# A change to a kernel

A Trainium2 kernel in raw Bass. Each change is traced through the code before it is run; then its result is given, and at the end why.

## The inputs

From the reference program:

~~~python
kernel_name = 'mk_sandwich_d1_jaxref_r4_a225a8'
_drawn_inputs = setup_inputs
def setup_inputs(seed: int=0):
    np.random.seed(seed)
    _w = jnp.asarray
    def _L0_attn_setup():
        import jax, jax.numpy as jnp
        import numpy as np
        import math
        B, N, D, H = (8, 1024, 256, 16)
        DH = D // H
        key = jax.random.key(seed)
        k1, k2, k3, k4 = jax.random.split(key, 4)
        s = 1.0 / math.sqrt(D)
        return {'x': jax.random.normal(k1, (B, N, D), dtype=jnp.float32), 'Wqk': jax.random.normal(k2, (D, D), dtype=jnp.float32) * s, 'Wv': jax.random.normal(k3, (D, D), dtype=jnp.float32) * s, 'Wo': jax.random.normal(k4, (D, D), dtype=jnp.float32) * s, 'tau': jnp.ones((H, 1, 1), dtype=jnp.float32)}
    _L0_attn_in = _L0_attn_setup()
    def _L0_ffn_setup():
        import jax, jax.numpy as jnp
        import numpy as np
        import math
        D_MODEL = 256
        D_FF = 1024
        NUM_EXPERTS = 8
        NUM_SHARED = 1
        E_ROUTED = NUM_EXPERTS - NUM_SHARED
        TOP_K = 2
        CAP_FACTOR = 1.25
        B, S = (4, 512)
        T = B * S
        CAPACITY = math.ceil(CAP_FACTOR * T * TOP_K / E_ROUTED)
        SHARED_SCALE = 1.0
        def _layernorm(x, g, b, eps=1e-05):
            mu = jnp.mean(x, axis=-1, keepdims=True)
            var = jnp.mean((x - mu) ** 2, axis=-1, keepdims=True)
            return (x - mu) * jax.lax.rsqrt(var + eps) * g + b
        key = jax.random.key(seed)
        ks = jax.random.split(key, 10)
        s = 0.02
        return {'x': jax.random.normal(ks[0], (B, S, D_MODEL), dtype=jnp.float32), 'ln_g': jnp.ones((D_MODEL,), jnp.float32), 'ln_b': jnp.zeros((D_MODEL,), jnp.float32), 'Wr': jax.random.normal(ks[1], (D_MODEL, E_ROUTED), jnp.float32) * s, 'W1': jax.random.normal(ks[2], (E_ROUTED, D_MODEL, D_FF), jnp.float32) * s, 'W3': jax.random.normal(ks[3], (E_ROUTED, D_MODEL, D_FF), jnp.float32) * s, 'W2': jax.random.normal(ks[4], (E_ROUTED, D_FF, D_MODEL), jnp.float32) * s, 'W1s': jax.random.normal(ks[5], (D_MODEL, D_FF), jnp.float32) * s, 'W3s': jax.random.normal(ks[6], (D_MODEL, D_FF), jnp.float32) * s, 'W2s': jax.random.normal(ks[7], (D_FF, D_MODEL), jnp.float32) * s}
    _L0_ffn_in = _L0_ffn_setup()
    _d = {'L0_attn_x': _L0_attn_in['x'], 'L0_attn_Wqk': _L0_attn_in['Wqk'], 'L0_attn_Wv': _L0_attn_in['Wv'], 'L0_attn_Wo': _L0_attn_in['Wo'], 'L0_attn_tau': _L0_attn_in['tau'], 'L0_ffn_ln_g': _L0_ffn_in['ln_g'], 'L0_ffn_ln_b': _L0_ffn_in['ln_b'], 'L0_ffn_Wr': _L0_ffn_in['Wr'], 'L0_ffn_W1': _L0_ffn_in['W1'], 'L0_ffn_W3': _L0_ffn_in['W3'], 'L0_ffn_W2': _L0_ffn_in['W2'], 'L0_ffn_W1s': _L0_ffn_in['W1s'], 'L0_ffn_W3s': _L0_ffn_in['W3s'], 'L0_ffn_W2s': _L0_ffn_in['W2s']}
    _x0 = _d['L0_attn_x']
    _d['L0_attn_x'] = jax.random.normal(jax.random.fold_in(jax.random.key(seed), 1), (4, 2048, 256), dtype=_x0.dtype)
    del _x0
    return _d
def setup_inputs(seed=0):
    import zlib
    import numpy as np
    out = dict(_drawn_inputs(seed))
    spreads = {'L0_attn_tau': (1.0, 0.2), 'L0_ffn_ln_g': (1.0, 0.2), 'L0_ffn_ln_b': (0.0, 0.1)}
    factors = {}
    for name, (base, spread) in spreads.items():
        noise = np.random.default_rng([zlib.crc32(name.encode()), seed]).standard_normal(out[name].shape)
        drawn = base * np.exp(spread * noise) if base else spread * noise
        out[name] = jnp.asarray(drawn.astype(out[name].dtype))
    for name, factor in factors.items():
        out[name] = (out[name] * factor).astype(out[name].dtype)
    return out
~~~

## The kernel

This version passes the check below. Parts that the changes do not touch are left out, as marked.

~~~python
from contextlib import ExitStack
import numpy as np
import concourse.bass as bass
from concourse import mybir
ALU = mybir.AluOpType
ACT = mybir.ActivationFunctionType
AX = mybir.AxisListType
F32 = mybir.dt.float32
F32R = mybir.dt.float32r
BF16 = mybir.dt.bfloat16
I32 = mybir.dt.int32
U32 = mybir.dt.uint32
P = 128
EPS = 1e-5
BIG = 3.0e38
OPEN = 4
# ... lines 17 to 29 left out
def sandwich_kernel(nc, x_in, Wqk, Wv, Wo, tau, ln_g, ln_b, Wr, W1, W3, W2, W1s, W3s, W2s, x_turned, out):
    B, N, D = x_in.shape
    T = B * N
    H = tau.shape[0]
    DH = D // H
    KC = D // P
# ... lines 36 to 38 left out
    E = Wr.shape[1]
    CAP = -(-int(NOMINAL_TOKENS * TOP_K * 5) // (4 * E))
    GT = 4
    GW = GT * P
    NT = T // P
    NG = T // GW
    GB = N // GW
# ... lines 46 to 52 stand in the diff
    TOK, GAP = D, D + 1
    SENT = 2 * GT * 16
    ROOM = ST * P
# ... lines 56 to 71 left out
    NZERO = HELD * GT + SPARE
    y_zero = y_d[FIRST * GW:T + SPARE * P, :].rearrange("(t p) d -> t p d", p=P)
    with ExitStack() as ctx:
# ... lines 75 to 78 left out
        bank = [ctx.enter_context(nc.psum_tensor(f"bank{i}", [P, 512], F32)) for i in range(8)]
# ... lines 80 to 115 left out
        hr = sb("hr", [P, KC, GW])
        rowsf = sb("rows", [P, 2 * GT * UW])
        rows = rowsf[:, :].rearrange("p (s t w) -> p s t w", s=2, w=UW)
        early = sb("early", [P, GT * UW])
        ubufs = [own[:, :], rowsf[:, 0:GT * UW], rowsf[:, GT * UW:2 * GT * UW], early[:, :]]
        u = [a.rearrange("p (t w) -> p t w", w=UW) for a in ubufs]
        by_tile = lambda a: a.rearrange("p (t d) -> p t d", d=D)
        ysb = sb("ysb", [P, 2, GT, D])
        hfull = sb("hfull", [P, KC, GW])
# ... lines 125 to 129 left out
        flat4 = lambda a: a.rearrange("p t d -> p (t d)")
        flat_h = lambda a: a[:, :, :].rearrange("p k n -> p (k n)")
        stage_first = [rowsf[:, 0:GT * D], rowsf[:, GT * D:2 * GT * D], flat4(ysb[:, 0, :, :])]
        stage_later = [flat4(xin[:, 0, :, :]), flat4(xin[:, 1, :, :]), flat4(xn[:, :, :])]
        turned_at = lambda b, q: ((hfull[:, :, :], act[:, 0:KC, :])[q] if b == 0 and q < 2 else
# ... lines 135 to 146 stand in the diff
        mv = sb("mv", [P, GT, 2])
        stX = sb("stX", [P, 2, GT, 6])
# ... lines 149 to 162 left out
        gs = flat4(ln_o[:, :, :]).rearrange("p (k j) -> p k j", k=KC)
        gf, tsb = by_tile(own[:, 0:KC * D]), by_tile(own[:, KC * D:2 * KC * D])
        sS = hr[:, 0, 0:KC * P].rearrange("p (k j) -> p k j", k=KC)
        sD = hr[:, 0, KC * P:2 * KC * P].rearrange("p (k j) -> p k j", k=KC)
        sQ = hr[:, 1, 0:KC * DH]
# ... lines 168 to 273 left out
        h_out = sem("h_out")
# ... lines 275 to 290 left out
        y_sb = sem("y_sb")
# ... lines 292 to 295 left out
        t_y = [sem(f"t_y{i}") for i in range(TY)]
# ... lines 297 to 302 left out
        t_sum = sem("t_sum")
# ... lines 304 to 306 left out
        t_out = [sem(f"t_out{i}") for i in range(TY)]
        NCONST = 23
        BEHIND = 3
        def act_freed(c, m):
            return OPEN + c.n * FM + (m - 1 if m < 2 else -2 if m == 2 else m - 2)
        H_LOADS = 16 * (GB - 1)
        MA, MP, MD, MC = 8, 9, 6, 8
        PIECES = 6
        class Chunk:
            def __init__(self, n, slot, wset, widths, landed, opening, expert=None, wide=False):
                self.n, self.slot, self.wset, self.widths = n, slot, wset, widths
                self.landed, self.expert, self.w = landed, expert, sum(widths)
                self.wide = wide
                self.held = isinstance(n, int) and n >= FIRST and expert is None
                self.opening = opening
        def chunk_from(c):
            return hfull[:, :, 0:c.w]
        def chunk_h(half, c):
            return half[:, c.slot, :, 0:c.w]
        def shared_chunk(b, j, wide=False):
            c = Chunk(b * GB + j, (j + HELD) % 2, 0, [P] * GT, b * H_LOADS + 16 * j, PIECES, wide=wide)
            c.stored = b * (8 * GB) + 16 * (j // 2)
            return c
        def expert_chunk(e, part, wset):
            widths = [P] * HALF if part == 0 else [P] * (HALF - 1) + [LASTW]
            c = Chunk(e * 2 + (FIRST + part), part, wset, widths, e * (16 * HALF) + 16 * HALF,
                      e * PIECES + 2 * PIECES, e, True)
            c.x = e * 2 + part
            return c
        def held_chunk(h):
            return Chunk(FIRST + 2 * E + h, h % 2, 0, [P] * GT, (B - 1) * H_LOADS + 16 * (GB - HELD + h),
                         (E + 2) * PIECES, wide=True)
        def first_chunks():
            cs = [shared_chunk(n // GB, n % GB, n >= FIRST - 2) for n in range(FIRST)]
            return list(zip([None] + cs[:-1], cs, cs[1:] + [expert_chunk(0, 0, 1)]))
        def routed_chunks(eng, body):
            body(shared_chunk(B - 1, GB - HELD - 1, True), expert_chunk(0, 0, 1), expert_chunk(0, 1, 1))
# ... lines 344 to 349 left out
        def held_chunks(body, between=lambda place: None):
            seq = [expert_chunk(E - 1, 1, 1)] + [held_chunk(h) for h in range(HELD)] + [None]
            for h in range(HELD):
                body(seq[h], seq[h + 1], seq[h + 2], lambda place: between(2 * FM * h + place))
        def hurried(prev, c):
            return prev is not None and prev.expert is not None and c.expert is None
        def stored(s):
            return sum((n + HELD) % 2 == s for n in range(FIRST))
        NCH = NG + 2 * E
# ... lines 359 to 362 left out
            return (wdn_hi[wset][:, m0:m0 + FM // 2, :], wdn_lo[wset][:, m0:m0 + FM // 2, :],
                    stage[j % 3].rearrange("p (m d) -> p m d", d=D))
# ... lines 365 to 372 stand in the diff
        schedule = [[] for _ in range(BEFORE + END)]
# ... lines 374 to 380 stand in the diff
        X_FIRST_AT = (("x_stats", (8, 9, 11, 13)), ("x_norm", (10, 12, 14, 15)), ("x_gram", (10, 12, 14, 15)),
                      ("x_turned", (14, 14, 14, 15)), ("x_keep", (16, 18, 24, 26)), ("x_low", (19, 20, 34, 34)))
# ... lines 383 to 390 left out
        def put_routing(b, origin, pairs, firsts, apart):
            for pair in range(2):
                put(b, origin, pair, zip(R_NAMES, pairs[pair]))
            for q in range(GB):
                put(b, origin, q, [(f"u_send{t}", firsts[q] + apart * t) for t in range(GT)])
        for name, places in X_FIRST_AT:
            for q, at in enumerate(places):
                put(0, -BEFORE, q, [(name, at)])
        put(0, -BEFORE, 0, zip(M_STEPS, M_FIRST_AT))
        put(0, -BEFORE, 0, [("scale_taus", 25)])
        for j, at in enumerate((17, 19, 19, 29, 33, 34)):
            put(0, -BEFORE, j, [("w_first", at)])
        for j, at in enumerate((19, 24, 24, 34, 38, 38)):
            put(0, -BEFORE, j, [("w_first_low", at)])
        for j, at in ((3, 21), (4, 22), (5, 23)):
            put(0, -BEFORE, j, [("w_load", at)])
        put(0, -BEFORE, 0, [("blank_row", 24)])
        put(0, -BEFORE, 0, [("silu_ready", 38)])
        for q, places in enumerate(((-14, -13, -12, -12, -11, -10, -8, -7, -6, 1, 2),
                                    (-13, -4, 0, 0, 1, 3, 5, 7, 8, 10, 11),
                                    (-9, 6, 8, 8, 9, 11, 13, 15, 16, 18, 19),
                                    (10, 14, 16, 16, 17, 19, 21, 23, 24, 26, 27))):
# ... lines 413 to 434 stand in the diff
        LOW_BEHIND = 2
        def opens(b, q):
            return b == 0 and q == 0
        def attend(steps, place):
            for name, b, q in schedule[BEFORE + place]:
# ... lines 440 to 443 left out
        def _(sp):
            for k in range(2):
                sp.dma_start(x2[:, k, :, :], x_t[k]).then_inc(xres_in[k], 16)
            for opened in (hT_ok, g_done, o_ok, m_act, lno_ok, x2_ok, *x2_out, u_ok, ut_ps, lg_ps,
                           lg_ok, r_slot, r_read, xhi_ok, xlo_ok, xn_ok, b_ps, ht_ps, h_out, act_ok, silu_ok, alo_ok, dn_done,
                           y_sb, *y_out):
                sp.sem_inc(opened, OPEN)
            def load_piece(w, j, up, dn, stage):
                if not (isinstance(w, int) and w == 0 and j < 3):
                    sp.wait_ge(w_lo, w * PIECES + (j - 2))
# ... lines 454 to 495 left out
                sp.dma_start(out_t[b * GB + q], x2[:, q % 2, :, :]).then_inc(x2_out[q % 2], 16)
            def next_res(b, q):
                if q < 2:
                    load_res(b, q + 2)
            def store_h(b, q):
                if q > 0:
                    sp.wait_ge(hT_ok, OPEN + b * (2 * GB) + (2 * q + 2))
                    sp.sem_inc(sp_go, 1)
                    sp.dma_start(hT_d[b * GB + q], flat_h(hr)).then_inc(h_out, 16)
            def blank_row(b, q):
                sp.dma_start(blank_rows, blank).then_inc(none_in, 16)
            def w_next(b, j):
# ... lines 508 to 512 left out
            def w_load(b, j):
                load_piece(0, j, [W1s, W3s], W2s[0], stage_first)
            steps = {"x_turned": load_turned, "x_first": first_x, "x_norm": next_x, "m_dots": first_res, "u_stats": store_x2, "u_turn0": next_res,
                     "u_turn1": store_h, "blank_row": blank_row, "w_load": w_load, "w_next": w_next}
            def load_h(b, j):
                n = b * GB + j
                sp.wait_ge(h_out, OPEN + b * H_LOADS + 16 * j)
                sp.sem_inc(sp_go, 1)
                sp.wait_ge(hlo_ok, n)
                sp.sem_inc(sp_go, 1)
                if j == 1:
                    sp.wait_ge(lg_ps, OPEN + b * GB + 1)
                    sp.sem_inc(sp_go, 1)
                sp.dma_start(flat_h(hfull), hT_d[n]).then_inc(h_in, 16)
            def store_y(b, j):
                sp.wait_ge(y_sb, OPEN + b * GB + (j + 1))
                sp.sem_inc(sp_go, 1)
                k = (j + HELD) % 2
                sp.dma_start(y_t[b * GB + j], ysb[:, k, :, :]).then_inc(y_out[k], 16)
            def weight(dst, src, done):
                sp.dma_start(dst if dst is tsb else dst[:, :, :],
# ... lines 534 to 554 left out
            sp.wait_ge(const_ok, NCONST)
            for place in range(-BEFORE, 0):
                attend(steps, place)
            def shared_places(n):
                b, j = n // GB, n % GB
                for place in range(2 * FM):
                    if place == (10 if n == 0 else 2) and j < GB - 1 and n + 1 < FIRST:
                        load_h(b, j + 1)
                    if place == 2 * BEHIND + 2 and n > 0:
                        store_y(*divmod(n - 1, GB))
                    attend(steps, 2 * FM * n + place)
            for n in range(FIRST):
                shared_places(n)
            store_y(B - 1, GB - HELD - 1)
            sp.wait_ge(zero_ok, 1)
            for j in range(NZERO):
                sp.dma_start(y_zero[j], zrow).then_inc(spare_out, 16)
            with sp.Fori(0, E - 1) as e:
                for j in range(PIECES):
                    load_piece(e + 2, j, [W1[e + 1], W3[e + 1]], W2[e + 1], stage_later)
            def load_held(h):
                sp.wait_ge(hlo_ok, held_chunk(h).n)
                sp.dma_start(flat_h(hfull), hT_d[FIRST + h]).then_inc(h_in, 16)
            load_held(0)
            for j in range(PIECES):
                load_piece(E + 1, j, [W1s, W3s], W2s[0], stage_later)
            load_held(1)
# ... lines 582 to 585 left out
            sp.wait_ge(w_lo, PIECES * (E + 2))
            for k in range(2):
                sp.wait_ge(x2_out[k], OPEN + 16 * (NG // 2))
                sp.wait_ge(added[k], 16 * HALF * E)
            def load_y(g):
# ... lines 591 to 596 stand in the diff
            sp.dma_start(close_x, out_t[CLOSE]).then_inc(t_x, 16)
            for g in range(TY, NG):
                sp.wait_ge(t_out[g % TY], 16)
                sp.sem_inc(sp_go, 1)
                load_y(g)
            for h in range(2):
                sp.wait_ge(t_half, h + 1)
                sp.sem_inc(sp_go, 1)
                sp.dma_start(out_t[CLOSE][:, 2 * h:2 * h + 2, :], close_x[:, 2 * h:2 * h + 2, :]).then_inc(t_end, 16)
            for k in range(TY):
                sp.wait_ge(t_out[k], 16 * len(range(k, CLOSE, TY)))
            sp.wait_ge(t_end, 32)
        @block.gpsimd
        def _(pool):
# ... lines 611 to 675 left out
            def zero_row(b, q):
                pool.wait_ge(m_pe, b * MP + 4)
                v.memset(zrow, 0.0).then_inc(zero_ok, 1)
            steps = {"x_stats": x_rstd, "o_stats": o_rstd, "u_stats": u_rstd, "zero_row": zero_row,
                     "u_send0": u_send(0), "u_send1": u_send(1), "u_send2": u_send(2), "u_send3": u_send(3)}
            for place in range(-BEFORE, END):
                attend(steps, place)
            def gather(e, part):
# ... lines 684 to 693 left out
                else:
                    for k in range(GB):
                        pool.wait_ge(sent[k], B * SENT)
# ... lines 697 to 713 left out
            def scatter(e, part, par):
                n = e * 2 + (FIRST + part)
                pool.wait_ge(e_dst, e * 2 + (part + 1))
                pool.wait_ge(y_sb, OPEN + n + 1)
# ... lines 718 to 723 left out
                for t in range(HALF):
                    w = LASTW if part * HALF + t == ST - 1 else P
                    pool.indirect_dma_start(y_d, bass.IndirectOffsetOnAxis(ap=scur[0:w, par, part, t:t + 1], axis=0),
                                            ysb[0:w, part, t, :], None, compute_op=ALU.add
# ... lines 728 to 758 left out
            def last_sum(g):
                pool.wait_ge(t_act, g + 1)
                pool.sem_inc(pool_go, 1)
                y = last_y[g % TY]
                pool.indirect_dma_start(out_near, bass.IndirectOffsetOnAxis(ap=outidx[:, GROUP[g]:GROUP[g] + 1], axis=0),
                                        flat4(y), None, compute_op=ALU.add).then_inc(t_out[g % TY], 16)
# ... lines 765 to 767 left out
            for g in range(CLOSE):
# ... lines 769 to 776 left out
            for late in (CLOSE - 3, CLOSE - 2):
                last_sum(late)
            for h in range(2):
                last_rstd(CLOSE, slice(2 * h, 2 * h + 2), NG + h)
            last_sum(CLOSE - 1)
        @block.scalar
        def _(act_e):
            s = nc.scalar
            def x_high(b, q):
# ... lines 786 to 793 left out
            def m_step(dst, src, ready, count, func=ACT.Copy):
                def step(b, q):
                    act_e.wait_ge(ready, b * (MP if ready is m_pe else MD) + count)
# ... lines 797 to 812 left out
            def o_apply(b, q):
                act_e.wait_ge(b_nb, b * GB + (q + 1))
                act_e.wait_ge(x2_ok, OPEN + b * GB + q)
                for t in range(GT):
                    ins = s.activation(ln_o[:, t, :], bank[o_bank(b, q) + t // 2][:, (t % 2) * D:(t % 2 + 1) * D],
                                       ACT.Identity, scale=rstdB[:, t:t + 1], bias=nbiasB[:, t:t + 1])
# ... lines 819 to 821 left out
            def u_keep(k):
                def step(b, q):
                    if opens(b, q) and k == 1:
                        return
                    act_e.wait_ge(ut_ps, OPEN + b * (2 * GB) + (2 * q + k + 1))
                    act_e.wait_ge(lg_ps, OPEN + b * GB + q)
                    if b == 0 and q == 0:
                        act_e.wait_ge(vec_in, 48)
                    if q == 0:
                        act_e.wait_ge(hlo_ok, b * GB)
                    else:
                        act_e.wait_ge(h_out, OPEN + b * H_LOADS + 16 * (q - 1))
                    if opens(b, q):
                        s.activation(h_hi[:, shared_chunk(0, 0).slot, 0, :], bank[6][:, :], ACT.Identity,
                                     scale=gcol[:, 0:1], bias=bcol[:, 0:1]).then_inc(first_hi, 1)
                    s.activation((hfull if q == 0 else hr)[:, k, :], bank[6 + k][:, :], ACT.Identity,
                                 scale=gcol[:, k:k + 1], bias=bcol[:, k:k + 1]).then_inc(hT_ok, 1)
                return step
            steps = {"x_high": x_high, "x_keep": x_keep, "m_gram": m_gram,
                     "m_keep_t": m_halves(tsb, (5, 4), 2, (1, 0)),
                     "m_exp": m_step(lc[:, :, :], lc[:, :, :], m_dve, 3, ACT.Exp),
                     "m_keep_n": m_halves(tsb, (6, 5), 6, (0, 1)),
                     "m_high": m_halves(m_hi, (4, 5), 8, (0, 1)),
                     "o_apply": o_apply, "u_turn0": u_keep(0), "u_turn1": u_keep(1)}
            def prep(c, k):
                if c.expert is not None:
                    act_e.wait_ge(ht_ps, OPEN + c.x * 2 + (k + 1))
                    act_e.wait_ge(hlo_ok, c.n)
                    s.activation(hfull[:, k, 0:c.w], bank[7][:, 0:c.w], ACT.Identity,
                                 scale=gcol[:, k:k + 1], bias=bcol[:, k:k + 1]).then_inc(hf_ok, 1)
                if k == KC - 1:
                    if c.expert is not None:
                        act_e.wait_ge(hf_ok, c.x * 2 + 2)
                    elif c.held or c.n % GB:
                        act_e.wait_ge(h_in, c.landed)
                    else:
                        act_e.wait_ge(hT_ok, OPEN + c.n * 2 + 2)
                    if not (isinstance(c.n, int) and c.n == 0):
                        act_e.wait_ge(b_ps, OPEN + (c.n - 1) * FM)
                    s.activation(chunk_h(h_hi, c), chunk_from(c), ACT.Copy).then_inc(hhi_ok, 1)
            def high_piece(w, j, wset, stage):
                if j == 0:
# ... lines 864 to 866 left out
                    elif not (isinstance(w, int) and w == 0):
                        act_e.wait_ge(dn_done, OPEN + w * (2 * FM) + FM * (FIRST - 4))
# ... lines 869 to 875 left out
            def take_y(c):
                act_e.wait_ge(dn_done, OPEN + c.n * FM + FM)
                if c.expert is None:
                    if isinstance(c.n, int) and c.n >= FIRST:
                        act_e.wait_ge(added[c.slot], 16 * HALF * E)
                    else:
                        act_e.wait_ge(y_out[c.slot], OPEN + c.stored)
                    for h in range(2):
                        ins = s.activation(flat4(ysb[:, c.slot, 2 * h:2 * h + 2, :]), bank[2 + h][:, :], ACT.Copy)
                else:
                    act_e.wait_ge(y_out[c.slot], OPEN + 16 * stored(c.slot))
                    act_e.wait_ge(ysb_free[c.slot], c.expert + 1)
                    act_e.wait_ge(e_gate, c.x + 1)
                    par = 1 - c.wset
                    for t, w in enumerate(c.widths):
                        ins = s.activation(ysb[0:w, c.slot, t, :], bank[2 + t // 2][0:w, (t % 2) * D:(t % 2 + 1) * D],
                                           ACT.Copy, scale=gate[0:w, par, c.slot, t:t + 1])
# ... lines 893 to 899 stand in the diff
                    a = bank[4 if c.wide and m % 2 else 0]
                    s.activation(act[:, m % 3, 0:c.w], a[:, 0:c.w], ACT.Silu).then_inc(silu_ok, 1)
                    ending = nxt is None and m == FM - 1
# ... lines 903 to 906 left out
                    elif prev is not None:
                        high(prev, FM - 1)
                    if m in (4, 5) and nxt is not None:
                        prep(nxt, m - 4)
# ... lines 911 to 916 stand in the diff
            steps["w_first"] = lambda b, j: high_piece(0, j, 0, stage_first)
            def h_first(b, q):
                slot = shared_chunk(0, 0).slot
                act_e.wait_ge(hT_ok, OPEN + 2)
                s.activation(h_hi[:, slot, 1, :], hfull[:, 1, :], ACT.Copy).then_inc(hhi_ok, 1)
# ... lines 922 to 926 left out
            for place in range(-BEFORE, 0):
                attend(steps, place)
            steps["w_high"] = lambda b, j: high_piece(1, j, 1, stage_later)
            for prev, c, nxt in first_chunks():
                body(prev, c, nxt, lambda place: attend(steps, 2 * FM * c.n + place))
            def body_and_weights(prev, c, nxt):
                def weights(place):
                    if place in WEIGHTS_AT and c.slot == 1:
                        high_piece(c.expert + 2, WEIGHTS_AT.index(place), 1 - c.wset, stage_later)
                body(prev, c, nxt, weights)
            routed_chunks(act_e, body_and_weights)
            def last_norm(g, half):
                if half == 0:
                    act_e.wait_ge(t_nb, g + 1)
                y = last_y[g % TY]
                for t in range(2 * half, 2 * half + 2):
                    ins = s.activation(y[:, t, :], y[:, t, :], ACT.Identity,
# ... lines 944 to 946 left out
            def last_pass(place):
                for g, at in enumerate(LAST_AT):
                    for half in range(2):
                        if place == at + 3 + half:
                            last_norm(g, half)
            held_chunks(body, last_pass)
            for place in range(HELD_PLACES, HELD_PLACES + 5):
                last_pass(place)
            act_e.wait_ge(t_nb, NG)
            for t in range(GT // 2):
                ins = s.activation(last_y[CLOSE % TY][:, t, :], last_y[CLOSE % TY][:, t, :], ACT.Identity,
                                   scale=t_scale[CLOSE % SLOTS][:, t:t + 1], bias=t_bias[CLOSE % SLOTS][:, t:t + 1])
            ins.then_inc(t_act, 1)
        @block.tensor
        def _(pe):
# ... lines 962 to 966 left out
            def x_gram(b, q):
# ... lines 968 to 971 left out
                for t in range(GT):
                    if b == 0 and t < GT - 1:
                        pe.wait_ge(xn_tile, q * (GT - 1) + t + 1)
                    elif b == 0:
# ... lines 976 to 1037 left out
            def o_mix(b, q):
# ... lines 1039 to 1041 left out
                elif q > 1:
# ... lines 1043 to 1078 left out
                    ins.then_inc(ut_ps, 1)
                return step
            def u_route(b, q):
                pe.wait_ge(hT_ok, OPEN + b * (2 * GB) + (2 * q + 2))
                if b == 0 and q == 0:
                    pe.wait_ge(vec_in, 48)
                h = hfull if q == 0 else hr
                for k in range(KC):
                    for quad in range(0, P, QUAD):
                        ins = t_.matmul(bank[7][quad:quad + QUAD, 0:GT * QUAD].rearrange("p (t r) -> p t r", r=QUAD),
                                        wr[:, k, :],
                                        h[:, k, :].rearrange("p (t r) -> p t r", r=P)[:, :, quad:quad + QUAD],
                                        start=(k == 0), stop=(k == KC - 1))
# ... lines 1092 to 1114 left out
            steps = {"x_gram": x_gram, "m_turn": m_turn, "m_cross": m_cross,
# ... lines 1116 to 1127 left out
            def up(c, m, first_wide):
# ... lines 1129 to 1132 left out
                elif m == 0:
                    pe.wait_ge(hlo_ok, c.n + 1)
                    pe.wait_ge(w_lo, c.opening)
                back = 1 if c.wide and not (first_wide and m == 0) else 0
                for which, freed, full in ((0, silu_ok, a_ps), (1, act_ok, b_ps)):
                    o = bank[(4 if c.wide and m % 2 else 0) + which][:, 0:c.w]
# ... lines 1139 to 1147 left out
            def down(c, m):
                pe.wait_ge(alo_ok, OPEN + c.n * FM + (m + 1))
                if m == 0:
                    pe.wait_ge(y_sb, OPEN + c.n)
# ... lines 1152 to 1161 left out
            def body(prev, c, nxt, between=lambda place: None):
                first_wide = c.wide and prev is not None and not prev.wide
                for m in range(FM):
                    up(c, m, first_wide)
                    between(2 * m)
                    if m in (4, 5) and nxt is not None and nxt.expert is not None:
                        turn(nxt, m - 4)
                    if m >= BEHIND:
                        down(c, m - BEHIND)
                    elif hurried(prev, c):
                        if m == 0:
                            for late in range(FM - BEHIND, FM):
                                down(prev, late)
                    elif prev is not None:
                        down(prev, m + FM - BEHIND)
# ... lines 1177 to 1195 left out
            for place in range(-BEFORE, 0):
                attend(opening_steps, place)
            for prev, c, nxt in first_chunks():
                body(prev, c, nxt, lambda place: attend(steps, 2 * FM * c.n + place))
            routed_chunks(pe, body)
            held_chunks(body)
            def down_last(c):
                for h in range(2):
                    for m in range(FM - BEHIND, FM):
# ... lines 1205 to 1215 left out
            down_last(held_chunk(HELD - 1))
        @block.vector
        def _(dve):
# ... lines 1219 to 1231 left out
            def x_stats(b, q):
# ... lines 1233 to 1239 left out
                v.tensor_scalar(veX[:, q, :], mvX[:, q % 2, :, 1], EPS, None, ALU.add).then_inc(a_var, 1)
            def x_norm(b, q):
# ... lines 1242 to 1260 left out
            M_AT = {"turn": 0, "pick": 1, "logits": 3, "softmax": 6}
            M_STEPS = MC
            gflat = flat4(gf)
            def m_sum(b, q):
                ch = Chain(dve, m_chain, b * M_STEPS + M_AT["turn"])
# ... lines 1266 to 1272 left out
                v.tensor_tensor(gf[:, 1, P:D], gs[:, 1, P:D], gs[:, 1, D + P:2 * D], ALU.add)
                v.tensor_copy(gf[:, 1, 0:P], gs[:, 1, D:D + P])
                ch.step(v.tensor_tensor(gf[:, 0, :], gs[:, 0, 0:D], gs[:, 0, D:2 * D], ALU.add))
            def m_sym(b, q):
# ... lines 1277 to 1281 left out
                v.tensor_tensor(gflat, gflat, bank[6][:, :], ALU.add).then_inc(m_dve, 1)
            def m_pick(b, q):
                ch = Chain(dve, m_chain, b * M_STEPS + M_AT["pick"])
                dve.wait_ge(lg_ps, OPEN + b * GB)
                dve.wait_ge(h_out, OPEN + b * H_LOADS)
# ... lines 1287 to 1290 left out
                ch.link(v.tensor_reduce(lc[:, :, :], sS.rearrange("p k (h e) -> p k e h", e=DH), AX.X, ALU.add))
# ... lines 1292 to 1295 left out
                v.tensor_reduce(small[:, 0, :], diag, AX.X, ALU.add)
            def m_logits(b, q):
                ch = Chain(dve, m_chain, b * M_STEPS + M_AT["logits"])
# ... lines 1299 to 1310 left out
            def m_softmax(b, q):
                ch = Chain(dve, m_chain, b * M_STEPS + M_AT["softmax"])
                dve.wait_ge(m_act, OPEN + b * MA + 4)
                ch.link(v.tensor_reduce(small[:, 2, :], lc[:, :, :], AX.X, ALU.add))
# ... lines 1315 to 1326 left out
            def o_stats(b, q):
# ... lines 1328 to 1334 left out
                v.scalar_tensor_tensor(out=veB[:, :], in0=veX[:, q, :], scalar=EPS, in1=mvB[:, :, 1],
                                       op0=ALU.mult, op1=ALU.add).then_inc(b_var, 1)
# ... lines 1337 to 1340 left out
            def x_part(b, q):
# ... lines 1342 to 1344 left out
            def add_half(h):
                dve.wait_ge((lno_half, lno_ok)[h], (1, OPEN + 1)[h])
                cut = slice(2 * h, 2 * h + 2)
                v.tensor_tensor(x2[:, 0, cut, :], ln_o[:, cut, :], x2[:, 0, cut, :], ALU.add).then_inc((x2_half, x2_ok)[h], 1)
                dve.wait_ge((x2_half, x2_ok)[h], (1, OPEN + 1)[h])
            def o_add(b, q):
# ... lines 1351 to 1355 left out
                v.tensor_tensor(x2[:, q % 2, :, :], ln_o[:, :, :], x2[:, q % 2, :, :], ALU.add).then_inc(x2_ok, 1)
            def u_stats(b, q):
# ... lines 1358 to 1362 left out
                v.tensor_scalar(ve2[:, :], mv2[:, :, 1], 1.0 + EPS, EPS * EPS, ALU.mult, ALU.add).then_inc(b_var2, 1)
            def u_norm(b, q):
# ... lines 1365 to 1369 left out
                elif q in (1, 2):
                    dve.wait_ge(w_lo, PIECES)
                elif q == 0:
# ... lines 1373 to 1383 left out
            def first_keep(b, q):
                if opens(b, q):
                    dve.wait_ge(ut_ps, OPEN + 2)
                    dve.wait_ge(vec_in, 48)
                    v.tensor_scalar(hfull[:, 1, :], bank[7][:, :], gcol[:, 1:2], bcol[:, 1:2],
                                    ALU.mult, ALU.add).then_inc(hT_ok, 1)
# ... lines 1390 to 1403 left out
            def r_top(b, pair):
# ... lines 1405 to 1407 left out
                v.scalar_tensor_tensor(out=lg, in0=oh[:, :, 0, :], scalar=-BIG, in1=lg,
                                       op0=ALU.mult, op1=ALU.add).then_inc(r_top_ok, 1)
# ... lines 1410 to 1416 left out
            def u_slot(b, pair):
# ... lines 1418 to 1420 left out
                ch.link(v.tensor_tensor(place_of[:, :, :, :], counts[pair].rearrange("p (t c e) -> p t c e", c=2, e=E), over_t,
                                        ALU.add))
                ch.link(v.tensor_tensor(carry[:, :, :], carry[:, :, :], totals[pair].rearrange("p (c e) -> p c e", e=E),
                                        ALU.add))
                dve.sem_inc(r_read, 1)
            def u_place(b, pair):
                ch = Chain(dve, s_chain, (b * 2 + pair) * S_STEPS + 2)
                by_tile = lambda a: a.rearrange("p t c e -> p (t c) e")
                ch.link(v.scalar_tensor_tensor(out=by_tile(lost[:, :, :, :]), in0=by_tile(place_of[:, :, :, :]),
# ... lines 1430 to 1433 left out
                ch.link(v.scalar_tensor_tensor(out=place_of[:, :, :, :], in0=place_of[:, :, :, :], scalar=float(ROOM - 1),
                                               in1=base[:, :, :].rearrange("p (a c) e -> p a c e", a=1
                                                                           ).broadcast_to([P, 2 * GT, 2, E]),
                                               op0=ALU.min, op1=ALU.add))
                ch.link(v.tensor_tensor(place_of[:, :, :, :], place_of[:, :, :, :], lost[:, :, :, :], ALU.max))
                ch.link(v.tensor_tensor(place_of[:, :, :, :], place_of[:, :, :, :], oh[:, :, :, :], ALU.mult))
                ch.link(v.tensor_reduce(pos[:, :, :], place_of[:, :, :, :], AX.X, ALU.add))
# ... lines 1441 to 1444 left out
            steps = {"x_stats": x_stats, "x_norm": x_norm, "x_part": x_part, "x_low": x_low, "o_add": o_add,
# ... lines 1446 to 1449 left out
            def low_piece(w, j, wset, stage):
                hi, lo, src = piece(j, wset, stage)
                dve.wait_ge(w_hi, w * PIECES + (j + 1))
                v.tensor_tensor(lo, src, hi.bitcast(F32), ALU.subtract).then_inc(w_lo, 1)
            def prep(c):
                if c.expert is not None:
# ... lines 1456 to 1470 left out
            def gates(c):
# ... lines 1472 to 1475 left out
                if not (isinstance(c.expert, int) and c.expert < 2):
                    dve.wait_ge(y_sb, OPEN + c.n - 3)
                ch.link(v.tensor_scalar(gsum[:, :], ex, 1.0, None, ALU.add))
# ... lines 1479 to 1481 left out
                v.scalar_tensor_tensor(out=gate[:, par, c.slot, :], in0=gdif[:, :], scalar=1.0, in1=grec[:, :],
                                       op0=ALU.add, op1=ALU.mult).then_inc(e_gate, 1)
            def body(prev, c, nxt, between=lambda place: None):
                for m in range(FM):
                    if m == 1 and prev is not None and prev.expert is not None:
                        gates(prev)
                    dve.wait_ge(silu_ok, OPEN + c.n * FM + (m + 1))
                    dve.wait_ge(b_ps, OPEN + c.n * FM + (m + 1))
                    v.tensor_tensor(act[:, m % 3, 0:c.w], bank[(4 if c.wide and m % 2 else 0) + 1][:, 0:c.w],
                                    act[:, m % 3, 0:c.w], ALU.mult).then_inc(act_ok, 1)
                    ending = nxt is None and m == FM - 1
# ... lines 1493 to 1496 left out
                    elif prev is not None:
                        low(prev, FM - 1)
                    if m == 6 and nxt is not None:
# ... lines 1500 to 1504 left out
            def scale_taus(b, q):
                dve.wait_ge(const_ok, NCONST)
                dve.wait_ge(tau_in, 16 * HB)
                v.tensor_reduce(own16, ident[:, :].rearrange("p (h e) -> p e h", e=DH), AX.X, ALU.add)
# ... lines 1509 to 1511 left out
            def h_first(b, q):
                slot = shared_chunk(0, 0).slot
                dve.wait_ge(hT_ok, OPEN + 2)
                for k, (ready, done) in enumerate(((first_hi, first_lo), (hhi_ok, hlo_ok))):
                    dve.wait_ge(ready, 1)
                    v.tensor_tensor(h_lo[:, slot, k, :], hfull[:, k, :], h_hi[:, slot, k, :].bitcast(F32),
# ... lines 1518 to 1520 left out
            for place in range(-BEFORE, 0):
                attend(steps, place)
            def indices(b, q):
# ... lines 1524 to 1527 left out
                ch.step(v.tensor_scalar(shift[:, :], carry[:, 0, :], -1.0, float(E * ROOM), ALU.mult, ALU.add))
                ch.step(v.tensor_tensor(filled[:, :], carry[:, 0, :], carry[:, 1, :], ALU.add))
# ... lines 1530 to 1532 left out
                ch.link(v.tensor_tensor(flat(moved), flat(moved), row1[:, :], ALU.add))
                ch.link(v.tensor_tensor(toblank, blankid[:, :], flat(moved), ALU.subtract))
                ch.link(v.tensor_tensor(toblank, toblank, flat(unfilled), ALU.mult))
                ch.step(v.tensor_tensor(gidx[:, :], flat(moved), toblank, ALU.add))
                ch.settle()
                dve.sem_inc(r_idx, 1)
            steps["w_low"] = lambda b, j: low_piece(1, j, 1, stage_later)
            steps["indices"] = indices
            for prev, c, nxt in first_chunks():
                body(prev, c, nxt, lambda place: attend(steps, 2 * FM * c.n + place))
            def body_and_weights(prev, c, nxt):
                def weights(place):
                    if place - LOW_BEHIND in WEIGHTS_AT and c.slot == 1:
                        low_piece(c.expert + 2, WEIGHTS_AT.index(place - LOW_BEHIND), 1 - c.wset, stage_later)
                body(prev, c, nxt, weights)
            routed_chunks(dve, body_and_weights)
            v.tensor_scalar(outidx[:, :], tokid[:, :].rearrange("p (g t) -> p g t", t=GT)[:, :, 0], 1.0 / GT, None,
                            ALU.mult).then_inc(t_idx, 1)
# ... lines 1551 to 1560 stand in the diff
                y, mvg = last_y[g % TY], t_mv[g % SLOTS]
                ch = Chain(dve, t_chain, 2 * g)
                for t in range(GT // 2, GT):
# ... lines 1564 to 1569 left out
                v.tensor_scalar(t_ve[g % SLOTS], mvg[:, :, 1], EPS, None, ALU.add).then_inc(t_var, 1)
# ... lines 1571 to 1574 left out
            def last_pass(place):
                for g, at in enumerate(LAST_AT):
                    if place == at + 1:
                        last_moments(g)
                for g, at in enumerate(LAST_AT):
                    if place == at:
                        last_stats(g)
                for g, at in enumerate(LAST_AT):
                    if place == at + 2:
                        last_bias(g)
            held_chunks(body, last_pass)
            last_pass(HELD_PLACES)
            y, slot_of = last_y[CLOSE % TY], CLOSE % SLOTS
            ch = Chain(dve, t_chain, 2 * CLOSE)
            def close_sum(h):
                dve.wait_ge((dn_half, dn_done)[h], (1, OPEN + NCH * FM)[h])
                half = flat4(y[:, 2 * h:2 * h + 2, :])
                v.tensor_tensor(half, half, bank[2 + h][:, :], ALU.add).then_inc(t_sum, 1)
                dve.wait_ge(t_sum, HELD + h)
# ... lines 1594 to 1596 left out
            def close_moments(h):
# ... lines 1598 to 1601 left out
                v.tensor_scalar(t_ve[slot_of][:, cut], t_mv[slot_of][:, cut, 1], EPS, None, ALU.add).then_inc(t_var, 1)
            dve.wait_ge(t_y[CLOSE % TY], 16 * (CLOSE // TY + 1))
# ... lines 1604 to 1615 left out
            v.tensor_tensor(flat4(close_x[:, 0:2, :]), flat4(close_x[:, 0:2, :]), flat4(y[:, 0:2, :]),
                            ALU.add).then_inc(t_half, 1)
            dve.wait_ge(t_rstd, NG + 1)
            ch.settle()
            for t in (2, 3):
                ins = v.scalar_tensor_tensor(out=close_x[:, t, :], in0=y[:, t, :], scalar=t_scale[slot_of][:, t:t + 1],
                                             in1=close_x[:, t, :], op0=ALU.mult, op1=ALU.add)
# ... lines 1623 to 1651 left out
~~~

## The check

Each version is built for the chip and then run in the instruction-level simulator with its race detector on. The run must end, and the outputs must be finite and agree with the reference within bounds. A version can fail by a data race, a semaphore race, a deadlock, NaN or inf, wrong values, a read of memory that it has not written, or a refusal by the build. The simulator fills memory that was never written with NaN and refuses most reads of bytes that still belong to an earlier tile.

## Change 1, to the kernel above

~~~diff
--- before.py
+++ after.py
@@ -46,7 +46,7 @@
     TB = N // P
     ST = -(-CAP // P)
     LASTW = CAP - (ST - 1) * P
-    HELD = 2
+    HELD = 3
     FIRST = NG - HELD
     HALF = ST // 2
     UW = D + 2
@@ -135,12 +135,12 @@
                                   xin[:, q % 2, :, :].rearrange("p t d -> p (t d)").rearrange("p (k n) -> p k n", k=KC))
         nothing = sb("nothing", [P, 1])
         center = ysb[:, 1, 0:KC, :]
-        TY = 13
+        TY = 12
         SLOTS = 5
         last_y = [xin[:, 0, :, :], xin[:, 1, :, :], xn[:, :, :], hr[:, :, :].rearrange("p k (t d) -> p (k t) d", d=D),
                   by_tile(early[:, 0:GT * D]), wvo[:, :, :, :].rearrange("p a k d -> p (a k) d"),
                   x2[:, 0, :, :], x2[:, 1, :, :], ln_o[:, :, :], by_tile(own[:, 0:GT * D]),
-                  by_tile(rowsf[:, 0:GT * D]), ysb[:, 1, :, :],
+                  by_tile(rowsf[:, 0:GT * D]),
                   hfull[:, :, :].rearrange("p k (t d) -> p (k t) d", d=D)]
         close_x = by_tile(rowsf[:, GT * D:2 * GT * D])
         st = sb("st", [P, GT, 6])
@@ -365,8 +365,8 @@
         LAST0 = 9
         CLOSE = NG - 1
         HELD_PLACES = 2 * FM * HELD
-        LAST_AT = [LAST0 + g * (HELD_PLACES - LAST0 - 4) // (CLOSE - 1) for g in range(CLOSE)]
-        GROUP = [*range(FIRST - 2), FIRST, FIRST - 2, FIRST - 1, CLOSE]
+        LAST_AT = [LAST0 + g * (HELD_PLACES - LAST0 - 8) // (CLOSE - 1) for g in range(CLOSE)]
+        GROUP = [*range(FIRST - 2), FIRST, FIRST - 2, FIRST - 1, FIRST + 1, CLOSE]
         PLACES = 2 * FM * GB
         BEFORE = 56
         END = 2 * FM * FIRST
@@ -374,7 +374,8 @@
         def put(b, origin, q, names):
             for name, at in names:
                 schedule[BEFORE + origin + at].append((name, b, q))
-        X_STEPS = (("x_stats", 0), ("x_norm", 3), ("x_high", 4), ("x_part", 5), ("x_gram", 7))
+        X_STEPS = (("x_stats", 0), ("x_norm", 3), ("x_high", 4), ("x_part", 5))
+        GRAM_AT = (None, (9, 12, 16, 19), (7, 11, 15, 19), (7, 11, 15, 19))
         T_STEPS = (("x_turned", (13, 16, 18, 20)), ("x_keep", (16, 18, 21, 23)), ("x_low", (17, 19, 22, 24)))
         M_STEPS = ("m_gram", "m_turn", "m_cross", "m_sym", "m_times_wqk", "m_keep_t", "m_dots", "m_pick", "m_rowdiag",
                    "m_logits", "m_exp", "m_softmax", "m_times_wo", "m_keep_n", "m_times_wv", "m_high", "m_low")
@@ -413,22 +414,25 @@
             put(0, 0, q, zip(O_NAMES, places))
         put(0, 0, 0, [("h_first", -5)])
         put_routing(0, 0, ((12, 14, 17, 18, 20), (28, 29, 31, 32, 33)), (21, 29, 37, 45), 2)
-        X_AT, M_AT, MIX_AT = (None, 14, 72, 131), (None, 34, 93, 152), (None, 46, 107, 164)
+        X_AT, M_AT, MIX_AT = (None, 14, 66, 115), (None, 34, 87, 136), (None, 46, 101, 148)
         for b in range(1, B):
             put(b, X_AT[b] - 8 if b > 1 else 0, 0, [("x_first", 0)])
             for q in range(GB):
                 put(b, X_AT[b] + 4 * q, q, X_STEPS)
                 put(b, X_AT[b], q, [(name, places[q]) for name, places in T_STEPS])
+                put(b, X_AT[b], q, [("x_gram", GRAM_AT[b][q])])
             put(b, M_AT[b], 0, zip(M_STEPS, M_AT_PLACES[b]))
             for q in range(GB):
                 put(b, MIX_AT[b] + 5 * q, q, O_STEPS)
-            if b < B - 1:
+            if b == 1:
                 put_routing(b, MIX_AT[b], ((21, 21, 23, 24, 25), (32, 34, 38, 39, 40)), (27, 35, 43, 51), 2)
+            elif b == 2:
+                put_routing(b, MIX_AT[b], ((21, 21, 22, 23, 24), (31, 32, 33, 34, 35)), (26, 33, 40, 47), 2)
             else:
-                put_routing(b, MIX_AT[b], ((21, 21, 23, 24, 25), (31, 31, 33, 33, 34)), (26, 30, 35, 39), 1)
+                put_routing(b, MIX_AT[b], ((21, 21, 24, 25, 26), (31, 31, 34, 34, 35)), (27, 31, 36, 40), 1)
         for j in range(PIECES):
-            put(B - 1, 0, j, [("w_next", 157 if j < 3 else 181 + 2 * j), ("w_high", 182 + 2 * j), ("w_low", 184 + 2 * j)])
-        put(B - 1, 0, 0, [("indices", 200), ("zero_row", 170)])
+            put(B - 1, 0, j, [("w_next", 141 if j < 3 else 165 + 2 * j), ("w_high", 166 + 2 * j), ("w_low", 168 + 2 * j)])
+        put(B - 1, 0, 0, [("indices", 184), ("zero_row", 154)])
         def o_bank(b, q):
             return 2 if isinstance(b, int) and b == 0 and q == 1 else 4
         WEIGHTS_AT = (1, 3, 5, 7, 9, 11)
@@ -591,6 +595,7 @@
                 sp.dma_start(last_y[g % TY], y_t[GROUP[g]]).then_inc(t_y[g % TY], 16)
             for g in range(TY - 1):
                 load_y(g)
+            load_held(HELD - 1)
             sp.wait_ge(hlo_ok, held_chunk(HELD - 1).n + 1)
             sp.sem_inc(sp_go, 1)
             load_y(TY - 1)
@@ -893,7 +898,7 @@
                 ins.then_inc(y_sb, 1)
             def body(prev, c, nxt, between=lambda place: None):
                 for m in range(FM):
-                    if m == (1 if hurried(prev, c) else BEHIND) and prev is not None:
+                    if m == 1 and hurried(prev, c):
                         take_y(prev)
                     act_e.wait_ge(a_ps, c.n * FM + (m + 1))
                     act_e.wait_ge(alo_ok, act_freed(c, m))
@@ -911,6 +916,8 @@
                     if ending:
                         between(2 * m)
                         high(c, m)
+                    if m == BEHIND - 1 and prev is not None and not hurried(prev, c):
+                        take_y(prev)
                     between(2 * m + 1)
             act_e.wait_ge(wvT_ps, 1)
             s.activation(wvT[:, :, :].rearrange("p k d -> p (k d)"), bank[6][:, :], ACT.Copy).then_inc(wvT_ok, 1)
@@ -1551,10 +1558,11 @@
             def last_stats(g):
                 y = last_y[g % TY]
                 dve.wait_ge(t_y[g % TY], 16 * (g // TY + 1))
-                if GROUP[g] == FIRST:
-                    dve.wait_ge(y_sb, OPEN + NCH - HELD + 1)
-                    v.tensor_tensor(flat4(y), flat4(y), flat4(ysb[:, 0, :, :]), ALU.add).then_inc(t_sum, 1)
-                    dve.wait_ge(t_sum, 1)
+                if GROUP[g] in range(FIRST, CLOSE):
+                    h = GROUP[g] - FIRST
+                    dve.wait_ge(y_sb, OPEN + NCH - HELD + h + 1)
+                    v.tensor_tensor(flat4(y), flat4(y), flat4(ysb[:, h, :, :]), ALU.add).then_inc(t_sum, 1)
+                    dve.wait_ge(t_sum, h + 1)
                 for t in range(GT // 2):
                     v.bn_stats(st[:, t, :], y[:, t, :])
             def last_moments(g):
~~~

### Trace

1. Hunks in order.
 - `HELD` 2→3, so `FIRST` goes 14→13 (NG = 8192/512 = 16, GB = 4, FM = 8, E = 7).
 - `TY` 13→12; `ysb[:, 1]` leaves `last_y`.
 - `LAST_AT` divisor term 4→8; `GROUP` gains `FIRST + 1`.
 - `x_gram` leaves `X_STEPS` for `GRAM_AT`.
 - `X_AT`, `M_AT`, `MIX_AT`: b=2 moves 6 places earlier and b=3 moves 16 earlier. Routing offsets are adjusted, and `w_next`, `w_high`, `w_low`, `indices`, `zero_row` move 16 earlier.
 - SP: `load_held(HELD - 1)` after the first load_y loop.
 - ACT: the unhurried `take_y(prev)` moves from the top of m=3 to the end of m=2, before `between(5)`.
 - DVE: `last_stats` adds `ysb[:, h]` for groups FIRST to CLOSE-1.

2. Slots and store counts. `shared_chunk` slot is (j+3)%2, so chunk 12 (j=0) has slot 1, and expert part 0 has slot 0. `c.stored` = 32b + 16(j//2) counts earlier stores of the same slot: j=0 and j=2 share one slot, j=1 and j=3 the other. stored(0) counts odd n below 13, which is 6; stored(1) is 7. These match `store_y`'s k.

3. h_in counts. `load_h` runs when j<3 and n+1<13. Batches 0 to 2 give 3·3·16 = 144. Batch 3 gives none, since 13<13 is false at n=12. held_chunk(0).landed = 144+16·1 = 160, then 176 and 192. SP issues load_held(0), (1) and (2), reaching 192. The counts meet.

4. Does the third held load deadlock? It waits `hlo_ok` ≥ 29, the low part of held chunk 1, produced while held chunk 0 runs. The y loads before it write other buffers (`last_y[0..10]`); hfull is index 11 and its load waits for hlo_ok ≥ 30. No y load for g ≥ 12 precedes it in SP order, so SP is not held by tail work.

5. Held sums. NCH = 30. For h=0 the wait is y_sb ≥ OPEN+28, for h=1 OPEN+29; 27 chunks come before held chunk 0. `t_sum` becomes 1 and 2, then `close_sum(0)` waits for HELD+0 = 3, its own increment. Held chunk 1 writes ysb slot 1 after `added[1]`, and slot 1 is no longer a `last_y` buffer. Held chunk 2 uses slot 0's index but is closed from banks 2 and 3, so it does not overwrite ysb slot 0.
 GROUP is 0..10, 13, 11, 12, 14, 15: 16 entries, each group once. LAST_AT[11] = 9+341//14 = 33 and LAST_AT[14] = 9+31 = 40. `take_y(held 1)` stands at m=2 of held chunk 2, before place 37, so it is ahead of 40.

6. Does the moved `take_y` lock with PE? PE issues down(prev, 7) at m=2 after up(c, 2) and place 4. ACT has already issued Silu for m=2 before it waits for dn_done. PE's down(c, 0) at m=3 needs y_sb, which follows. Only a PE step at place 4 that needs an ACT step of place 5 would lock; most schedule offsets are left out, so this stays unproved rather than found.

7. Wide banks. `first_chunks` makes n ≥ FIRST-2 = 11 wide, so banks 4 and 5 alternate from place 176 instead of 192. Batch 3's mixing moved 16 as well, so that relation to bank 4 is kept.

8. Relations that did not move: chunk n still runs at places 16n to 16n+15, whatever HELD is. Batch 3's opening chunk is still n=12, and chunk 11 is still prepared during chunk 10. Which batch 3 steps depend on that? `u_keep` for q=0 writes hfull and has `act_e.wait_ge(hlo_ok, b * GB)`, which for b=3 is hlo_ok ≥ 12. The counter's meaning: `up` waits for `hlo_ok` c.n+1 and `load_h` for n, one count per chunk. So 12 means that chunk 11's low half exists.

9. Who makes chunk 11's low half? DVE prepares the next chunk at `if m == 6`, in chunk 10. It subtracts h_hi, which ACT writes in `prep(nxt, m - 4)` under `if m in (4, 5)`: for a shared chunk the whole copy and `hhi_ok` come at k=1, so m=5 of chunk 10, around places 170 and 171. ACT is a strict FIFO, as the Trainium skill's PSUM page states. Every ACT step that waits for hlo_ok ≥ 12 must therefore stand later than that point in ACT's program.

10. Where does `u_turn0` for (b=3, q=0) stand? O_STEPS is left out, but its offsets are common to batches 1, 2 and 3: `put(b, MIX_AT[b] + 5 * q, q, O_STEPS)`. Batch 1 bounds them. ACT's prep of chunk 4 (4 % GB = 0) takes the branch `act_e.wait_ge(hT_ok, OPEN + c.n * 2 + 2)`, i.e. OPEN+10. Those two last increments come from ACT's own u_keep(0) and u_keep(1) of (b=1, q=0). The prep is in chunk 3 at m=5, places 58 and 59. With MIX_AT[1] = 46, unchanged, both offsets must be at most 13 or batch 1 itself would hang.

11. Apply the bound. Before: 164+x with x ≤ 13 reaches up to 177, which can be later than 171; an offset of about 8 to 12 satisfies both. Batch 2 now: 101+x, wait hlo_ok ≥ 8, ACT prep of chunk 7 in chunk 6 at about 106 to 107; the same offsets still fit. Batch 3 now: 148+x ≤ 161. That is chunk 10's m=0 at the latest, and chunk 10's m=5 prep stands at 170.

12. Follow it. ACT reaches u_keep(0) for (3, 0) by place 161 and waits for hlo_ok ≥ 12. At most chunk 10's low half is done, so hlo_ok = 11. The 12th needs h_hi of chunk 11, whose ACT copy is behind the blocked wait. SP may well load hfull with chunk 11 at place 162, but that does not help. DVE soon waits for silu_ok from ACT, and PE for alo_ok and silu_ok. Could another increment lift hlo_ok? `h_first` gives chunk 0's and nothing printed adds one outside the per-chunk low parts; an extra count would also break `up`'s guard. hlo_ok is not among the semaphores raised by OPEN.

13. Remaining places. `indices` at 184 is after the last routing step 148+35 = 183; u_send ends at 148+40+3 = 191, below END = 208. Zeroing covers HELD·GT+SPARE tiles from FIRST·GW, consistent with three held groups.

14. Weighing: the cycle of steps 8 to 12 lies inside ACT's own queue and holds on every schedule. It rests on a bound forced by batch 1's unchanged place. The possible lock of step 6 is weaker and unproved. The tail bookkeeping closes. The forecast is a hang in chunk 9 or 10, before any output is complete.

Verdict before the run: it deadlocks (chance of passing: 12 in 100).

### Result

The version deadlocked.

~~~text
DeadlockException: Deadlock detected!
simulate(): machine quiescent with 45 timeline(s) still parked — deadlock:
  core 0 I-1063: parked on SemWait { wait: SyncWait { sync_type: semaphore, id: 149, ant_name: Some("b_var2"), wait_mode: sem_ge_imm, wait_value: Some(14), wait_reg: None }, receive_overhead_ns: 35 }
  core 0 I-11908: parked on SemWait { wait: SyncWait { sync_type: semaphore, id: 193, ant_name: Some("silu_ok"), wait_mode: sem_ge_imm, wait_value: Some(85), wait_reg: None }, receive_overhead_ns: 11 }
  core 0 I-2682: parked on SemWait { wait: SyncWait { sync_type: semaphore, id: 190, ant_name: Some("hlo_ok"), wait_mode: sem_ge_imm, wait_value: Some(12), wait_reg: None }, receive_overhead_ns: 8 }
  core 0 I-434: parked on SemWait { wait: SyncWait { sync_type: semaphore, id: 151, ant_name: Some("u_ok"), wait_mode: sem_ge_imm, wait_value: Some(18), wait_reg: None }, receive_overhead_ns: 0 }
  core 0 I-7175: parked on SemWait { wait: SyncWait { sync_type: semaphore, id: 193, ant_name: Some("silu_ok"), wait_mode: sem_ge_imm, wait_value: Some(85), wait_reg: None }, receive_overhead_ns: 29 }
[cut]
~~~

## Trying a fix

Step 12 found it: the parked `hlo_ok` 12 is ACT's `u_keep(0)` for (3, 0), and `silu_ok` 85 is chunk 10's first Silu behind it. Restoring `MIX_AT[3]` to 164 needs its weight pieces, `indices` and the wide-bank start to follow. The message is cut.

~~~diff
--- before.py
+++ after.py
@@ -338,5 +338,5 @@
                          (E + 2) * PIECES, wide=True)
         def first_chunks():
-            cs = [shared_chunk(n // GB, n % GB, n >= FIRST - 2) for n in range(FIRST)]
+            cs = [shared_chunk(n // GB, n % GB, n >= FIRST - 1) for n in range(FIRST)]
             return list(zip([None] + cs[:-1], cs, cs[1:] + [expert_chunk(0, 0, 1)]))
         def routed_chunks(eng, body):
@@ -415,5 +415,5 @@
         put(0, 0, 0, [("h_first", -5)])
         put_routing(0, 0, ((12, 14, 17, 18, 20), (28, 29, 31, 32, 33)), (21, 29, 37, 45), 2)
-        X_AT, M_AT, MIX_AT = (None, 14, 66, 115), (None, 34, 87, 136), (None, 46, 101, 148)
+        X_AT, M_AT, MIX_AT = (None, 14, 66, 115), (None, 34, 87, 136), (None, 46, 101, 164)
         for b in range(1, B):
             put(b, X_AT[b] - 8 if b > 1 else 0, 0, [("x_first", 0)])
@@ -432,6 +432,6 @@
                 put_routing(b, MIX_AT[b], ((21, 21, 24, 25, 26), (31, 31, 34, 34, 35)), (27, 31, 36, 40), 1)
         for j in range(PIECES):
-            put(B - 1, 0, j, [("w_next", 141 if j < 3 else 165 + 2 * j), ("w_high", 166 + 2 * j), ("w_low", 168 + 2 * j)])
-        put(B - 1, 0, 0, [("indices", 184), ("zero_row", 154)])
+            put(B - 1, 0, j, [("w_next", 141 if j < 3 else 181 + 2 * j), ("w_high", 182 + 2 * j), ("w_low", 184 + 2 * j)])
+        put(B - 1, 0, 0, [("indices", 200), ("zero_row", 154)])
         def o_bank(b, q):
             return 2 if isinstance(b, int) and b == 0 and q == 1 else 4
~~~

`u_keep` for (3, 0) returns to its earlier place, after chunk 11's low half. Wide banks start again at place 192, after the mixing. The last `u_send` stands at 207, below `END` = 208, and `indices` at 200 follows routing at 199. PE's expert `turn` in chunk 12 stands at that place too, but DVE reaches it without that turn. Three held chunks have not yet run, so the tail is the larger risk. Chance of passing: 66 in 100.

The patched version passed the check.

The pass confirms that the mixing at 164 with its followers runs to the end with three held chunks. The patched version was not run on a chip. The patch cures the fault and gives up part of the change: batch 3's mixing, routing and later weight steps lose their sixteen places, and wide banks start at chunk 12. That the weight pieces need to follow was a guess at left-out lines. A smaller shift of `MIX_AT[3]` might also serve (not run).

## Why change 1 failed

The rule: a wait in an in-order queue must not stand ahead of work in that queue which the awaited increment needs. It comes from the semaphore order in the code and the strict FIFO that the Trainium skill's PSUM page gives ScalarE. Before the change, the mixing at 164 kept `u_keep` behind the prep. A chip would hang too (not run).

The trace in hindsight. Steps 8, 9 and 12 decided it, with the places of steps 10 and 11.

Step 10 is false in "at most 13": 46+13 = 59 is `between(2 * m + 1)`, which runs after the prep in m=5, so the bound is 12. It carries into step 11: "up to 177" should be 176 and "≤ 161" should be 160. The conclusion stands. Step 1 misnames the changed term of `LAST_AT`: the 4 that became 8 is in the dividend, and the divisor `CLOSE - 1` did not change. Nothing rests on that.

`O_STEPS` is left out, and step 11 takes the lower end of "about 8 to 12" only from ACT's prep at places 170 and 171. DVE's `if m == 6` follows its wait for that m's Silu and its low part of m=5, which needs the `high(c, m - 1)` that ACT issues after place 172, so at 164 the step has to stand at place 173 or later: an offset of at least 9. The stall before chunk 10's first Silu puts it at 11 or less.

Step 6's open doubt about the moved `take_y` is settled for the simulator and this schedule, since the patched version keeps that move and passed.

To carry over. When a software-pipelined stage is moved earlier against a fixed chunk loop, recheck each wait it makes on a per-chunk counter: no work that the awaited count needs, directly or through another engine, may sit later in the program of the in-order engine that waits. A bound on an unseen offset can come from an unmoved batch that uses the same offsets.
